# A change to a kernel

A Trainium2 kernel in raw Bass. Each change is traced through the code before it is run; then its result is given, and at the end why.

## The inputs

From the reference program:

~~~python
kernel_name = 'mk_vit_tower_postln_d1_tok_img1024_r4_32d1c8'
~~~

The reference program's inputs, by name, type and shape:

~~~text
x: float32 [16, 3, 96, 96]
L0_tok_ln1_w: float32 [768]
L0_tok_W: float32 [256, 768]
L0_tok_ln2_w: float32 [256]
L0_attn_Wq: float32 [2048, 256]
L0_attn_Wk: float32 [2048, 256]
L0_attn_Wv: float32 [2048, 256]
L0_attn_Wo: float32 [256, 2048]
L0_attn_lambda_q1: float32 [8, 128]
L0_attn_lambda_k1: float32 [8, 128]
L0_attn_lambda_q2: float32 [8, 128]
L0_attn_lambda_k2: float32 [8, 128]
L0_attn_rms_scale: float32 [256]
L0_ffn_Wg: float32 [256, 8]
L0_ffn_W1: float32 [8, 256, 352]
L0_ffn_W2: float32 [8, 256, 352]
L0_ffn_W3: float32 [8, 352, 256]
L0_ffn_Ws1: float32 [256, 704]
L0_ffn_Ws2: float32 [256, 704]
L0_ffn_Ws3: float32 [704, 256]
~~~

## The kernel

This version passes the check below. Parts that the changes do not touch are left out, as marked.

~~~python
from contextlib import ExitStack
import concourse.bass as bass
from concourse import mybir
F32 = mybir.dt.float32
F32R = mybir.dt.float32r
U32 = mybir.dt.uint32
ACT = mybir.ActivationFunctionType
ALU = mybir.AluOpType
AX_X = mybir.AxisListType.X
P = 128
IMAGES = 16
IMG_TOK = 36
TOK = IMAGES * IMG_TOK
TILES = 5
TROWS = [min(P, TOK - P * t) for t in range(TILES)]
D = 256
DC = D // P
PATCH = 768
KC = PATCH // P
HEADS = 8
HALF = TOK // 2
GRP = 2 * IMG_TOK
GRPS = HALF // GRP
UNITS = 2 * HEADS
EXPERTS = 8
SHARED0 = 64
CHUNKS = 28
SHARED_CHUNKS = 6
EPS = 1e-5
# ... lines 30 to 32 left out
def build(nc, x, tokw, consts, pe_tab, g2, wqk, wv, wo, ident_d, masks, wg, s12, s3, w12, w3, out):
    ctx = ExitStack()
    with ctx:
        def sb(name, shape, dt=F32):
            return ctx.enter_context(nc.sbuf_tensor(name, shape, dt))
        def sem(name):
            return ctx.enter_context(nc.semaphore(name))
        region = sb("region", [P, TILES * PATCH])
        xr = region[:, :].rearrange("p (t f) -> p t f", t=TILES)
        xg_raw = region[0:GRP, 0:2 * GRPS * D].rearrange("p (g d) -> p g d", d=D)
# ... lines 43 to 45 left out
        h2T = [split_region[:, i * DC * TOK:(i + 1) * DC * TOK].rearrange("p (k n) -> p k n", k=DC) for i in range(2)]
# ... lines 47 to 51 left out
        tw = sb("tw", [P, KC, D])
        tws = [sb(f"tws{i}", [P, KC, D], F32R) for i in range(2)]
        cst = sb("cst", [P, KC + 2 + 4 * HEADS])
        gam1 = cst[:, 0:KC]
        rms = cst[:, KC:KC + 2]
        lam4 = cst[:, KC + 2:KC + 2 + 4 * HEADS].rearrange("p (i j h) -> p i j h", i=2, j=2)
        ident = sb("ident", [P, P])
        ones = sb("ones", [P, P])
        pet = sb("pet", [P, TILES, D])
        g2b = sb("g2b", [P, D])
        mask_raw = sb("mask_raw", [2, GRP + HALF])
        mask = sb("mask", [2, GRP + HALF], F32R)
        bns = sb("bns", [P, TILES, 2, 6])
        mv = sb("mv", [P, TILES, 2])
        rstd = sb("rstd", [P, TILES])
        mhalf = sb("mhalf", [P, TILES])
        h = sb("h", [P, TILES, D])
        hT = [sb(f"hT{i}", [P, DC, TOK], F32R) for i in range(2)]
        xg = [sb(f"xg{i}", [GRP, 2 * GRPS, D], F32R) for i in range(2)]
        lprod = sb("lprod", [P, 2 * HEADS])
        lexp = sb("lexp", [P, 2 * HEADS])
        nlam = sb("nlam", [P, HEADS])
        qk_raw = sb("qk_raw", [P, 2, 4 * D])
        v_raw = sb("v_raw", [P, 2, 2 * D])
        o_raw = sb("o_raw", [P, 2, 2 * D])
        qks = [sb(f"qks{i}", [P, 2, 4 * D], F32R) for i in range(2)]
# ... lines 78 to 92 left out
        wgr = sb("wgr", [P, DC, EXPERTS])
        wgs = [sb(f"wgs{i}", [P, DC, EXPERTS], F32R) for i in range(2)]
# ... lines 95 to 99 left out
        prb = sb("prb", [P, TILES, 4])
        gate = sb("gate", [P, 2, TILES, EXPERTS])
        gateT = sb("gateT", [EXPERTS, TOK])
# ... lines 103 to 109 left out
        ps = ctx.enter_context(nc.psum_tensor("ps", [P, 8, 512], F32))
        h_dram = nc.dram_tensor("h_scratch", (TOK, D), F32, kind="Internal").ap()
        g_dram = nc.dram_tensor("gate_scratch", (EXPERTS * 11, TOK), F32, kind="Internal").ap()
        ld_const = sem("ld_const")
        ld_mask = sem("ld_mask")
        ld_tw = sem("ld_tw")
        h_stored = sem("h_stored")
        ld_xg = sem("ld_xg")
        g_stored = sem("g_stored")
# ... lines 119 to 125 stand in the diff
        dve_t = sem("dve_t")
        pe_z = sem("pe_z")
        stat2 = sem("stat2")
        h_part = sem("h_part")
        h_ready = sem("h_ready")
        pe_ht = sem("pe_ht")
        act_ht = sem("act_ht")
        dve_ht = sem("dve_ht")
        tw_scaled = sem("tw_scaled")
        tw_hi = sem("tw_hi")
        tw_lo = sem("tw_lo")
        xg_hi = sem("xg_hi")
        xg_lo = sem("xg_lo")
        lam_prod = sem("lam_prod")
        pe_lam = sem("pe_lam")
        lam_exp = sem("lam_exp")
        lam_part = sem("lam_part")
        lam_ready = sem("lam_ready")
        mask_ready = sem("mask_ready")
        wg_split = sem("wg_split")
# ... lines 146 to 173 left out
        hi_qk = sem("hi_qk")
        lo_qk = sem("lo_qk")
        hi_v = sem("hi_v")
        lo_v = sem("lo_v")
# ... lines 178 to 184 stand in the diff
        dve_h2t = sem("dve_h2t")
        pe_route = sem("pe_route")
        dve_small = sem("dve_small")
        act_small = sem("act_small")
        gate_ready = sem("gate_ready")
        pe_gt = sem("pe_gt")
        gt_ready = sem("gt_ready")
# ... lines 192 to 196 left out
        act_sil = sem("act_sil")
        pool_gate = sem("pool_gate")
        dve_h = sem("dve_h")
# ... lines 200 to 205 left out
        stat4 = sem("stat4")
# ... lines 207 to 209 left out
        ld_qk = [sem(f"ld_qk{i}") for i in range(2)]
# ... lines 211 to 216 left out
        def tcols(t):
            return slice(P * t, P * t + TROWS[t])
        def up_rows(c):
            return SHARED0 if c == 0 else P
        @block.sync
        def _(sp):
# ... lines 223 to 230 stand in the diff
            sp.dma_start(pet[:, 0:4, :], pe_tab[0:512, :].rearrange("(t p) d -> p t d", p=P)).then_inc(ld_const, 16)
            sp.dma_start(pet[0:64, 4, :], pe_tab[512:TOK, :]).then_inc(ld_const, 16)
            sp.dma_start(wgr[:], wg).then_inc(ld_const, 16)
            sp.dma_start(mask_raw[:], masks).then_inc(ld_mask, 16)
            sp.dma_start(qk_raw[:, 1, :], wqk[1, :, :]).then_inc(ld_qk[1], 16)
# ... lines 236 to 238 left out
            for t in range(TILES):
                sp.wait_ge(h_ready, t + 1)
# ... lines 241 to 247 left out
            def head_pair(i):
                for r in range(2):
                    hd = 2 + 2 * i + r
                    sp.wait_ge(lo_qk, 2 * i + r + 1)
                    sp.dma_start(qk_raw[:, r, :], wqk[bass.ds(hd, 1), :, :].rearrange("a p n -> p (a n)")).then_inc(ld_qk[r], 16)
                    sp.wait_ge(lo_v, 2 * i + r + 1)
                    sp.dma_start(v_raw[:, r, :], wv[bass.ds(hd, 1), :, :].rearrange("a p n -> p (a n)")).then_inc(ld_v[r], 16)
                    sp.wait_ge(lo_o, 2 * i + r + 1)
# ... lines 256 to 264 stand in the diff
                                 g_dram[bass.ds(4 * i + b, 1), :].broadcast_to([32, TOK])).then_inc(ld_g[r], 16)
            def load_w(c, r):
                sp.wait_ge(lo_12, c - 1)
# ... lines 268 to 279 stand in the diff
                load_gate(c - SHARED_CHUNKS, r4)
                load_w(c, r4 % 2)
# ... lines 282 to 286 left out
            for t in range(TILES):
                sp.wait_ge(y_done, t + 1)
                sp.dma_start(out[P * t:P * t + TROWS[t], :], h[0:TROWS[t], t, :]).then_inc(out_stored, 16)
            sp.wait_ge(out_stored, 16 * TILES)
        def mm3(o, lhs, rhs, first, last):
            nc.tensor.matmul(o, lhs[0], rhs[0], start=first, stop=False)
            nc.tensor.matmul(o, lhs[0], rhs[1], start=False, stop=False)
# ... lines 294 to 300 stand in the diff
                if t >= 2:
                    pe.wait_ge(dve_t, 2 * (t - 1))
                for k in range(KC):
                    l = nc.tensor.transpose(ps[:, 2 * (t % 2) + k // 3, P * (k % 3):P * (k % 3) + n],
                                            xr[0:n, t, P * k:P * k + P], ident[0:n, 0:n])
                    if k % 3 == 2:
                        l.then_inc(pe_t, 1)
            def token_product(t):
# ... lines 309 to 315 stand in the diff
                    l = mm3(ps[0:n, 4 + t % 2, 0:D], [a[:, k, tcols(t)] for a in xT], [a[:, k, :] for a in tws],
                            k == 0, k == KC - 1)
                l.then_inc(pe_z, 1)
            def h_transposes(t):
                n = TROWS[t]
                pe.wait_ge(h_ready, t + 1)
                if t >= 2:
                    pe.wait_ge(dve_ht, t - 1)
# ... lines 324 to 346 stand in the diff
                    else:
# ... lines 348 to 354 left out
            def scores(u, it):
# ... lines 356 to 414 left out
            def output_tiles(hd, it, tiles):
                for t in tiles:
# ... lines 417 to 427 left out
                    for k in range(DC):
# ... lines 429 to 434 stand in the diff
                    project(s + 1, it, 1)
                if 1 <= s <= UNITS:
                    attn_transpose(s, it)
                if s + 1 < UNITS:
# ... lines 439 to 449 left out
                if 1 <= s <= UNITS:
# ... lines 451 to 457 stand in the diff
                    step(4 + r, i)
            for s in range(12, 19):
                step(s)
            pe.wait_ge(dve_f, 5 * HEADS)
            for t in range(TILES):
# ... lines 463 to 466 left out
                for k in range(DC):
# ... lines 468 to 479 stand in the diff
                if v % 2 == 0:
                    pe.wait_ge(lo_12, c + 1 + 2 * it)
                if v >= 2:
                    pe.wait_ge(act_sil, v - 1 + 4 * it)
                for i in range(2):
                    if v >= 2 and i == 1:
                        pe.wait_ge(dve_h, v - 1 + 4 * it)
                    for k in range(DC):
                        l = mm3(ps[0:m, 2 * (v % 2) + i, 0:HALF], [a[:, cs, i, k, 0:m] for a in w12s],
                                [a[:, k, cols] for a in h2T], k == 0, k == DC - 1)
                    l.then_inc(pe_up, 1)
            def down(v, it=0):
                c, cs, m = v // 2, (v // 2) % 2, up_rows(v // 2)
                if v % 2 == 0:
                    pe.wait_ge(lo_3, c + 1 + 2 * it)
                pe.wait_ge(dve_hl, v + 1 + 4 * it)
                for k in range(DC):
                    l = mm3(ps[:, 4 + 2 * (v % 2) + k, 0:HALF], [a[0:m, cs, P * k:P * k + P] for a in w3s],
                            [a[0:m, v % 2, :] for a in hh], c == 0, c == CHUNKS - 1)
# ... lines 499 to 515 stand in the diff
                    down(4 + r, i)
            for v in range(52, 56):
                if v + 2 < 2 * CHUNKS:
                    up(v + 2)
# ... lines 520 to 529 left out
        def _(act):
            def copy(o, i, scale=1.0):
# ... lines 532 to 539 stand in the diff
                    act.wait_ge(pe_t, 2 * t + b + 1)
                    copy(xT[0][:, 3 * b:3 * b + 3, tcols(t)],
                         ps[:, 2 * (t % 2) + b, 0:384].rearrange("p (k n) -> p k n", k=3)[:, :, 0:n]).then_inc(act_t, 1)
            def h_hi(t):
                n = TROWS[t]
# ... lines 545 to 557 stand in the diff
            def step(s, it=0):
                if s + 1 < UNITS:
                    proj_hi(s + 1, it, 0)
                    proj_hi(s + 1, it, 1)
                if 1 <= s <= UNITS:
                    act.wait_ge(pe_pt, s + 4 * it)
                    copy(aT[0][:], ps[0:GRP, 6, 0:HALF]).then_inc(act_pt, 1)
# ... lines 565 to 570 left out
                if 1 <= s <= UNITS:
                    u = s - 1
                    for k in range(DC):
                        act.wait_ge(pe_ax, 2 * u + k + 1 + 8 * it)
                        copy(axT[0][:, k, :], ps[:, k, 0:HALF]).then_inc(act_ax, 1)
                    for e in range(DC):
                        act.wait_ge(pe_o, 2 * u + e + 1 + 8 * it)
                        copy(oT[0][:, (u // 2) % 2, e, HALF * (u % 2):HALF * (u % 2) + HALF], ps[:, 2 + e, 0:HALF],
                             rms[:, e:e + 1]).then_inc(act_hi, 1)
                        if u >= 1 and e == 0:
                            act.wait_ge(pool_sq, u + 4 * it)
# ... lines 582 to 588 stand in the diff
                if s % 2 == 0 and s < UNITS:
# ... lines 590 to 593 left out
                    copy(vs[0][:, hd % 2, :], v_raw[:, hd % 2, :]).then_inc(hi_v, 1)
                    if hd >= 2:
# ... lines 596 to 602 stand in the diff
                    step(4 + r, i)
            for s in range(12, 17):
                step(s)
            for t in range(TILES):
                n = TROWS[t]
# ... lines 608 to 615 stand in the diff
                if v >= 2:
                    act.wait_ge(dve_h, v - 1 + 4 * it)
                nc.scalar.activation(sil[0:m, v % 2, :], ps[0:m, 2 * (v % 2), 0:HALF], ACT.Silu).then_inc(act_sil, 1)
            def hidden_hi(v, it=0):
                m = up_rows(v // 2)
                act.wait_ge(dve_h, v + 1 + 4 * it)
# ... lines 622 to 636 stand in the diff
        @block.vector
        def _(dve):
            V = nc.vector
            V.memset(mhalf[:], -0.5)
            V.memset(ones[:], 1.0)
            V.memset(logit[:], 0.0)
            V.memset(ms[:], 1.0)
# ... lines 644 to 654 stand in the diff
                for b in range(2):
                    l = V.bn_stats(bns[0:n, t, b, :], xr[0:n, t, 384 * b:384 * b + 384])
                l.then_inc(stat1, 1)
                dve.wait_ge(stat1, 2 * t + 1)
# ... lines 659 to 665 stand in the diff
                n = TROWS[t]
                for b in range(2):
                    dve.wait_ge(act_t, 2 * t + b + 1)
                    c = slice(3 * b, 3 * b + 3)
                    V.tensor_tensor(xT[1][:, c, tcols(t)],
                                    ps[:, 2 * (t % 2) + b, 0:384].rearrange("p (k n) -> p k n", k=3)[:, :, 0:n],
                                    xT[0][:, c, tcols(t)].bitcast(F32), ALU.subtract).then_inc(dve_t, 1)
# ... lines 673 to 692 stand in the diff
                V.tensor_tensor(hT[1][:, :, tcols(t)],
                                ps[:, 6 + t % 2, 0:D].rearrange("p (k n) -> p k n", k=DC)[:, :, 0:n],
# ... lines 695 to 729 stand in the diff
                return a[:, :].rearrange("p (j g) -> p j g", j=2)
# ... lines 731 to 734 left out
            def subtract_max(u, it):
# ... lines 736 to 738 left out
                for j in range(2):
# ... lines 740 to 753 stand in the diff
                V.tensor_tensor(qkT[1][:, j, :], ps[:, j, 0:HALF], qkT[0][:, j, :].bitcast(F32),
                                ALU.subtract).then_inc(dve_q, 1)
            def add_tiles(hd, it, tiles):
                for t in tiles:
                    n = TROWS[t]
                    if t == 0:
                        dve.wait_ge(pool_rinv, hd + 1 + 2 * it)
                        if hd >= 1:
                            dve.wait_ge(dve_f, 5 * hd + 10 * it)
                    dve.wait_ge(pe_f, 5 * hd + t + 1 + 10 * it)
                    V.scalar_tensor_tensor(h[0:n, t, :], ps[0:n, (6, 7, 6, 7, 6)[t], 0:D], rinv[0:n, t:t + 1], h[0:n, t, :],
                                           ALU.mult, ALU.add).then_inc(dve_f, 1)
            def step(s, it=0):
# ... lines 767 to 779 left out
                if s % 2 == 1 and s >= 3:
# ... lines 781 to 786 left out
                    V.tensor_scalar(ms[0:64, 4:5], ps[0:64, 7, 4:5], c / D, EPS * c, ALU.mult, ALU.add).then_inc(dve_stat, 1)
                if 1 <= s <= UNITS:
                    for k in range(DC):
# ... lines 790 to 802 stand in the diff
                    for e in range(DC):
                        dve.wait_ge(act_o, 2 * u + e + 1 + 8 * it)
# ... lines 805 to 811 stand in the diff
                    step(4 + r, i)
            def split12_hi(c, it=0):
                m = up_rows(c)
                if c >= 2:
                    dve.wait_ge(pe_up, 4 * (c - 1) + 8 * it)
                dve.wait_ge(ld_12[c % 2], 16 * (c // 2 + 1 + it))
                V.tensor_copy(w12s[0][:, c % 2, :, :, 0:m], r12[:, c % 2, :, :, 0:m]).then_inc(hi_12, 1)
            def split3_hi(c, it=0):
                m = up_rows(c)
                if c >= 2:
                    dve.wait_ge(pe_dn, 2 * (c - 1) + 4 * it)
                dve.wait_ge(ld_3[c % 2], 16 * (c // 2 + 1 + it))
                V.tensor_copy(w3s[0][0:m, c % 2, :], r3[0:m, c % 2, :]).then_inc(hi_3, 1)
# ... lines 825 to 833 left out
            def norm_stats(t, start, done):
                n = TROWS[t]
                V.bn_stats(bns[0:n, t, 0, :], h[0:n, t, :]).then_inc(done, 1)
                dve.wait_ge(done, start + 2 * t + 1)
                V.bn_aggr(mv[0:n, t, :], bns[0:n, t, 0, :]).then_inc(done, 1)
            dve.wait_ge(dve_f, 5 * HEADS)
            for t in range(TILES):
# ... lines 841 to 847 stand in the diff
                n = TROWS[t]
                dve.wait_ge(act_h2t, t + 1)
                V.tensor_tensor(h2T[1][:, :, tcols(t)],
                                ps[:, 4 + t % 2, 0:D].rearrange("p (k n) -> p k n", k=DC)[:, :, 0:n],
                                h2T[0][:, :, tcols(t)].bitcast(F32), ALU.subtract).then_inc(dve_h2t, 1)
            def route():
                dve.wait_ge(pe_route, 1)
                dve.wait_ge(iota_ready, 1)
                V.tensor_copy(logit[:, 0:4, :], ps[:, 6, 0:32].rearrange("p (t e) -> p t e", e=EXPERTS))
                V.tensor_copy(logit[0:64, 4, :], ps[0:64, 6, 32:40]).then_inc(dve_small, 1)
# ... lines 858 to 882 left out
            def hidden(v, it=0):
                m = up_rows(v // 2)
                if v < 2 * SHARED_CHUNKS:
                    dve.wait_ge(act_sil, v + 1 + 4 * it)
                else:
                    dve.wait_ge(pool_gate, v - 2 * SHARED_CHUNKS + 1 + 4 * it)
                dve.wait_ge(pe_up, 2 * v + 2 + 8 * it)
                if v >= 2:
                    dve.wait_ge(act_h, v - 1 + 4 * it)
                    dve.wait_ge(dve_hl, v - 1 + 4 * it)
                V.tensor_tensor(hraw[0:m, v % 2, :], ps[0:m, 2 * (v % 2) + 1, 0:HALF], sil[0:m, v % 2, :],
                                ALU.mult).then_inc(dve_h, 1)
            def hidden_lo(v, it=0):
                m = up_rows(v // 2)
                dve.wait_ge(act_h, v + 1 + 4 * it)
# ... lines 898 to 923 stand in the diff
                V.tensor_copy(yT[:, k, 0:HALF], ps[:, 4 + k, 0:HALF]).then_inc(y_ready, 1)
            for t in range(TILES):
                n = TROWS[t]
                dve.wait_ge(pe_yt, t + 1)
                V.tensor_tensor(h[0:n, t, :], ps[0:n, t % 4, 0:D], h[0:n, t, :], ALU.add).then_inc(y_tok, 1)
                dve.wait_ge(y_tok, t + 1)
# ... lines 930 to 936 stand in the diff
        def _(pool):
            G = nc.gpsimd
# ... lines 939 to 971 stand in the diff
                    pool.wait_ge(hi_qk, hd + 1 + 2 * it)
                    lo(qks[1][:, hd % 2, :], qk_raw[:, hd % 2, :], qks[0][:, hd % 2, :], lo_qk)
                if s % 2 == 1 and 0 <= s - 1 < UNITS:
# ... lines 975 to 1006 left out
            def split12_lo(c, it=0):
                m = up_rows(c)
                pool.wait_ge(hi_12, c + 1 + 2 * it)
                lo(w12s[1][:, c % 2, :, :, 0:m], r12[:, c % 2, :, :, 0:m], w12s[0][:, c % 2, :, :, 0:m], lo_12)
            def split3_lo(c, it=0):
                m = up_rows(c)
                pool.wait_ge(hi_3, c + 1 + 2 * it)
                lo(w3s[1][0:m, c % 2, :], r3[0:m, c % 2, :], w3s[0][0:m, c % 2, :], lo_3)
            step(16)
            step(17)
            split12_lo(0)
# ... lines 1018 to 1024 stand in the diff
                    pool.wait_ge(act_sil, v + 1 + 4 * it)
                    if v % 2 == 0:
                        g = c - SHARED_CHUNKS
                        gate_loads(g, it)
# ... lines 1029 to 1039 stand in the diff
                ffn_step(v)
            def ffn_step8(v, i):
                c = v // 2
                cols = slice(HALF * (v % 2), HALF * (v % 2) + HALF)
                pool.wait_ge(act_sil, v + 1 + 8 * i)
                if v % 2 == 0:
# ... lines 1046 to 1061 stand in the diff
    from concourse.bass_utils import run_bass_kernel_spmd as run
    f = {k: np.asarray(v) for k, v in inputs.items()}
# ... lines 1064 to 1105 left out
~~~

## The check

Each version is built for the chip and then run in the instruction-level simulator with its race detector on. The run must end, and the outputs must be finite and agree with the reference within bounds. A version can fail by a data race, a semaphore race, a deadlock, NaN or inf, wrong values, a read of memory that it has not written, or a refusal by the build. The simulator fills memory that was never written with NaN and refuses most reads of bytes that still belong to an earlier tile.

## Change 1, to the kernel above

~~~diff
--- before.py
+++ after.py
@@ -119,7 +119,12 @@
         out_stored = sem("out_stored")
         mem_ready = sem("mem_ready")
         stat1 = sem("stat1")
-        rstd_ready = sem("rstd_ready")
+        rstd1 = sem("rstd1")
+        rstd2 = sem("rstd2")
+        rstd3 = sem("rstd3")
+        rstd4 = sem("rstd4")
+        ld_ident = sem("ld_ident")
+        eps_added = sem("eps_added")
         xn_ready = sem("xn_ready")
         pe_t = sem("pe_t")
         act_t = sem("act_t")
@@ -178,7 +183,6 @@
         hi_o = sem("hi_o")
         lo_o = sem("lo_o")
         stat3 = sem("stat3")
-        stat3a = sem("stat3a")
         h2_ready = sem("h2_ready")
         pe_h2t = sem("pe_h2t")
         act_h2t = sem("act_h2t")
@@ -223,8 +227,8 @@
             for t in range(TILES):
                 sp.dma_start(xr[0:TROWS[t], t, :], x[P * t:P * t + TROWS[t], :]).then_inc(ld_x[t], 16)
                 if t == 0:
-                    sp.dma_start(ident[:], ident_d).then_inc(ld_const, 16)
-                    sp.dma_start(cst[:], consts).then_inc(ld_const, 16)
+                    sp.dma_start(ident[:], ident_d).then_inc(ld_ident, 16)
+                    sp.dma_start(cst[:], consts).then_inc(ld_tw, 16)
                     sp.dma_start(tw[:], tokw).then_inc(ld_tw, 16)
             sp.dma_start(qk_raw[:, 0, :], wqk[0, :, :]).then_inc(ld_qk[0], 16)
             sp.dma_start(g2b[:], g2.broadcast_to([P, D])).then_inc(ld_const, 16)
@@ -256,9 +260,6 @@
                     sp.dma_start(o_raw[:, r, :], wo[bass.ds(hd, 1), :, :].rearrange("a p n -> p (a n)")).then_inc(ld_o[r], 16)
             with sp.Fori(0, HEADS // 2 - 1) as i:
                 head_pair(i)
-            sp.wait_ge(gt_ready, 1)
-            sp.dma_start(g_dram.rearrange("(e k) n -> e k n", k=11),
-                         gateT[:, :].unsqueeze(1).broadcast_to([EXPERTS, 11, TOK])).then_inc(g_stored, 16)
             def load_gate(i, r):
                 for b in range(4):
                     sp.dma_start(gates[32 * b:32 * b + 32, r, :],
@@ -268,12 +269,16 @@
                 sp.dma_start(r12[:, r, :, :, :], w12[bass.ds(c - 1, 1), :, :].rearrange("a p n -> p (a n)")).then_inc(ld_12[r], 16)
                 sp.wait_ge(lo_3, c - 1)
                 sp.dma_start(r3[:, r, :], w3[bass.ds(c - 1, 1), :, :].rearrange("a p n -> p (a n)")).then_inc(ld_3[r], 16)
-            load_w(2, 0)
+            for c in range(2, 5):
+                load_w(c, c % 2)
+            sp.wait_ge(gt_ready, 1)
+            sp.dma_start(g_dram.rearrange("(e k) n -> e k n", k=11),
+                         gateT[:, :].unsqueeze(1).broadcast_to([EXPERTS, 11, TOK])).then_inc(g_stored, 16)
+            load_w(5, 1)
             sp.wait_ge(g_stored, 16)
             for r in range(4):
                 load_gate(r, r)
-            load_w(3, 1)
-            for c in range(4, 10):
+            for c in range(6, 10):
                 load_w(c, c % 2)
             def gate_rest(c, r4):
                 sp.wait_ge(pool_gate, 2 * (c - 4 - SHARED_CHUNKS) + 2)
@@ -294,7 +299,7 @@
             return nc.tensor.matmul(o, lhs[1], rhs[0], start=False, stop=last)
         @block.tensor
         def _(pe):
-            pe.wait_ge(ld_const, 16 * 6)
+            pe.wait_ge(ld_ident, 16)
             def patch_transposes(t):
                 n = TROWS[t]
                 pe.wait_ge(xn_ready, t + 1)
@@ -309,7 +314,7 @@
                 n = TROWS[t]
                 pe.wait_ge(dve_t, 2 * (t + 1))
                 if t == 0:
-                    pe.wait_ge(tw_lo, 1)
+                    pe.wait_ge(tw_lo, 2)
                 if t >= 2:
                     pe.wait_ge(h_ready, t - 1)
                 for k in range(KC):
@@ -324,23 +329,31 @@
                 for k in range(DC):
                     l = nc.tensor.transpose(ps[:, 6 + t % 2, P * k:P * k + n], h[0:n, t, P * k:P * k + P], ident[0:n, 0:n])
                 l.then_inc(pe_ht, 1)
-            for t in range(TILES + 2):
-                if t < TILES:
-                    patch_transposes(t)
-                if 1 <= t <= TILES:
-                    token_product(t - 1)
-                if t >= 2:
-                    h_transposes(t - 2)
-            pe.wait_ge(lam_prod, 1)
-            pe.wait_ge(mem_ready, 1)
-            nc.tensor.matmul(ps[:, 0, 0:2 * HEADS], ones[:, :], lprod[:, :], start=True, stop=True).then_inc(pe_lam, 1)
+            def lambda_sums():
+                pe.wait_ge(mem_ready, 1)
+                pe.wait_ge(lam_prod, 1)
+                nc.tensor.matmul(ps[:, 7, 0:2 * HEADS], ones[:, :], lprod[:, :], start=True, stop=True).then_inc(pe_lam, 1)
+            patch_transposes(0)
+            lambda_sums()
+            patch_transposes(1)
+            token_product(0)
+            patch_transposes(2)
+            token_product(1)
+            patch_transposes(3)
+            token_product(2)
+            h_transposes(0)
+            patch_transposes(4)
+            token_product(3)
             pe.wait_ge(lam_exp, 1)
+            h_transposes(1)
+            token_product(4)
+            h_transposes(2)
             def project(u, it, j):
                 hd, hs, bank = u // 2, (u // 2) % 2, j
                 if j == 0:
                     pe.wait_ge(lo_qk, hd + 1 + 2 * it)
-                    if u == 0:
-                        pe.wait_ge(dve_ht, TILES)
+                    if u <= 1:
+                        pe.wait_ge(dve_ht, 3 if u == 0 else TILES)
                 if u >= 3:
                     if j < 2:
                         pe.wait_ge(dve_ax, 2 * (u - 3) + j + 1 + 8 * it)
@@ -429,6 +442,11 @@
                         l = mm3(ps[0:n, bank, 0:D], [a[:, hd % 2, k, tcols(t)] for a in oT],
                                 [a[:, hd % 2, k * D:k * D + D] for a in os_], k == 0, k == DC - 1)
                     l.then_inc(pe_f, 1)
+            for j in range(4):
+                project(0, 0, j)
+            h_transposes(3)
+            h_transposes(4)
+            scores(0, 0)
             def step(s, it=0):
                 if s + 1 < UNITS:
                     project(s + 1, it, 0)
@@ -451,7 +469,7 @@
                     values(s - 1, it)
                 if s + 1 < UNITS:
                     scores(s + 1, it)
-            for s in range(-1, 4):
+            for s in range(0, 4):
                 step(s)
             with pe.Fori(0, 2) as i:
                 for r in range(4):
@@ -468,12 +486,6 @@
                     l = nc.tensor.transpose(ps[:, 4 + t % 2, P * k:P * k + n], h[0:n, t, P * k:P * k + P], ident[0:n, 0:n])
                 l.then_inc(pe_h2t, 1)
             pe.wait_ge(dve_h2t, TILES)
-            pe.wait_ge(wg_split, 2)
-            for t in range(TILES):
-                for k in range(DC):
-                    l = mm3(ps[0:TROWS[t], 6, EXPERTS * t:EXPERTS * t + EXPERTS], [a[:, k, tcols(t)] for a in h2T],
-                            [a[:, k, :] for a in wgs], k == 0, k == DC - 1)
-            l.then_inc(pe_route, 1)
             def up(v, it=0):
                 c, cs, m = v // 2, (v // 2) % 2, up_rows(v // 2)
                 cols = slice(HALF * (v % 2), HALF * (v % 2) + HALF)
@@ -499,17 +511,29 @@
                 l.then_inc(pe_dn, 1)
             up(0)
             up(1)
+            pe.wait_ge(wg_split, 2)
+            for t in range(TILES):
+                for k in range(DC):
+                    l = mm3(ps[0:TROWS[t], 6, EXPERTS * t:EXPERTS * t + EXPERTS], [a[:, k, tcols(t)] for a in h2T],
+                            [a[:, k, :] for a in wgs], k == 0, k == DC - 1)
+            l.then_inc(pe_route, 1)
             up(2)
+            down(0)
+            up(3)
+            pe.wait_ge(dve_small, 1)
+            down(1)
+            up(4)
+            down(2)
+            up(5)
+            down(3)
             pe.wait_ge(gate_ready, 1)
-            for t in range(TILES):
-                l = nc.tensor.transpose(ps[0:EXPERTS, 6 + t // 3, P * (t % 3):P * (t % 3) + TROWS[t]],
+            pe.wait_ge(act_sil, 5)
+            pe.wait_ge(dve_h, 5)
+            for t in range(TILES):
+                l = nc.tensor.transpose(ps[0:EXPERTS, t // 3, P * (t % 3):P * (t % 3) + TROWS[t]],
                                         gate[0:TROWS[t], 0, t, :], ident[0:TROWS[t], 0:TROWS[t]])
             l.then_inc(pe_gt, 1)
             pe.wait_ge(gt_ready, 1)
-            down(0)
-            for v in range(1, 4):
-                up(v + 2)
-                down(v)
             with pe.Fori(0, 12) as i:
                 for r in range(4):
                     up(6 + r, i)
@@ -532,8 +556,6 @@
                 return nc.scalar.activation(o, i, ACT.Copy, scale=scale)
             act.wait_ge(tw_scaled, 1)
             copy(tws[0][:], tw[:]).then_inc(tw_hi, 1)
-            act.wait_ge(ld_qk[0], 16)
-            copy(qks[0][:, 0, :], qk_raw[:, 0, :]).then_inc(hi_qk, 1)
             def patches_hi(t):
                 n = TROWS[t]
                 for b in range(2):
@@ -545,13 +567,18 @@
                 act.wait_ge(pe_ht, t + 1)
                 copy(hT[0][:, :, tcols(t)],
                      ps[:, 6 + t % 2, 0:D].rearrange("p (k n) -> p k n", k=DC)[:, :, 0:n]).then_inc(act_ht, 1)
-            for t in range(TILES + 2):
-                if t < TILES:
-                    patches_hi(t)
-                if t >= 2:
-                    h_hi(t - 2)
+            patches_hi(0)
             act.wait_ge(pe_lam, 1)
-            nc.scalar.activation(lexp[:], ps[:, 0, 0:2 * HEADS], ACT.Exp).then_inc(lam_exp, 1)
+            nc.scalar.activation(lexp[:], ps[:, 7, 0:2 * HEADS], ACT.Exp).then_inc(lam_exp, 1)
+            patches_hi(1)
+            act.wait_ge(ld_qk[0], 16)
+            copy(qks[0][:, 0, :], qk_raw[:, 0, :]).then_inc(hi_qk, 1)
+            patches_hi(2)
+            patches_hi(3)
+            h_hi(0)
+            patches_hi(4)
+            h_hi(1)
+            h_hi(2)
             def proj_hi(u, it, j):
                 act.wait_ge(pe_q, 4 * u + j + 1 + 16 * it)
                 copy(qkT[0][:, j, :], ps[:, j, 0:HALF]).then_inc(act_q, 1)
@@ -582,7 +609,7 @@
                         nc.scalar.activation(sq[:, e, :], ps[:, 2 + e, 0:HALF], ACT.Square).then_inc(act_o, 1)
                 if s % 2 == 1 and (s + 3) // 2 < HEADS:
                     hd = (s + 3) // 2
-                    if s >= 1:
+                    if hd >= 2:
                         act.wait_ge(pe_q, 8 * (hd - 1) + 16 * it)
                     act.wait_ge(ld_qk[hd % 2], 16 * (hd // 2 + 1 + it))
                     copy(qks[0][:, hd % 2, :], qk_raw[:, hd % 2, :]).then_inc(hi_qk, 1)
@@ -596,7 +623,15 @@
                         act.wait_ge(pe_f, 5 * (hd - 1) + 10 * it)
                     act.wait_ge(ld_o[hd % 2], 16 * (hd // 2 + 1 + it))
                     copy(os_[0][:, hd % 2, :], o_raw[:, hd % 2, :]).then_inc(hi_o, 1)
-            for s in range(-1, 4):
+            for j in range(4):
+                proj_hi(0, 0, j)
+            h_hi(3)
+            h_hi(4)
+            act.wait_ge(ld_qk[1], 16)
+            copy(qks[0][:, 1, :], qk_raw[:, 1, :]).then_inc(hi_qk, 1)
+            act.wait_ge(ld_xg, 16)
+            copy(xg[0][:], xg_raw).then_inc(xg_hi, 1)
+            for s in range(0, 4):
                 step(s)
             with act.Fori(0, 2) as i:
                 for r in range(4):
@@ -608,8 +643,6 @@
                 act.wait_ge(pe_h2t, t + 1)
                 copy(h2T[0][:, :, tcols(t)],
                      ps[:, 4 + t % 2, 0:D].rearrange("p (k n) -> p k n", k=DC)[:, :, 0:n]).then_inc(act_h2t, 1)
-            act.wait_ge(dve_small, 3)
-            nc.scalar.activation(prb[:, :, 1:2], prb[:, :, 0:1], ACT.Exp).then_inc(act_small, 1)
             def silu(v, it=0):
                 m = up_rows(v // 2)
                 act.wait_ge(pe_up, 2 * v + 1 + 8 * it)
@@ -622,15 +655,16 @@
                 if v >= 2:
                     act.wait_ge(pe_dn, v - 1 + 4 * it)
                 copy(hh[0][0:m, v % 2, :], hraw[0:m, v % 2, :]).then_inc(act_h, 1)
-            silu(0)
-            for v in range(3):
-                silu(v + 1)
+            for v in range(4):
+                silu(v)
                 hidden_hi(v)
+                if v == 1:
+                    act.wait_ge(dve_small, 3)
+                    nc.scalar.activation(prb[:, :, 1:2], prb[:, :, 0:1], ACT.Exp).then_inc(act_small, 1)
             with act.Fori(0, 13) as i:
                 for r in range(4):
                     silu(4 + r, i)
-                    hidden_hi(3 + r, i)
-            hidden_hi(55)
+                    hidden_hi(4 + r, i)
             act.wait_ge(pe_dn, 2 * CHUNKS)
             for k in range(DC):
                 copy(yT[:, k, HALF:TOK], ps[:, 6 + k, 0:HALF]).then_inc(y_ready, 1)
@@ -644,11 +678,16 @@
             V.memset(mv[:], 1.0).then_inc(mem_ready, 1)
             dve.wait_ge(mem_ready, 1)
             def scale_tok_weights():
-                dve.wait_ge(ld_const, 96)
-                dve.wait_ge(ld_tw, 16)
+                dve.wait_ge(ld_tw, 32)
                 for k in range(KC):
                     l = V.tensor_scalar(tw[:, k, :], tw[:, k, :], gam1[:, k:k + 1], None, ALU.mult)
                 l.then_inc(tw_scaled, 1)
+                V.tensor_tensor(lprod[:, :].rearrange("p (i h) -> p i h", i=2), lam4[:, :, 0, :], lam4[:, :, 1, :],
+                                ALU.mult).then_inc(lam_prod, 1)
+            def tok_weights_lo():
+                dve.wait_ge(tw_hi, 1)
+                V.tensor_tensor(tws[1][:, 3:KC, :], tw[:, 3:KC, :], tws[0][:, 3:KC, :].bitcast(F32),
+                                ALU.subtract).then_inc(tw_lo, 1)
             def patch_norm(t):
                 n = TROWS[t]
                 dve.wait_ge(ld_x[t], 16)
@@ -659,7 +698,7 @@
                 V.bn_aggr(mv[0:n, t, :], bns[0:n, t, :, :].rearrange("p b s -> p (b s)")).then_inc(stat1, 1)
             def patch_apply(t):
                 n = TROWS[t]
-                dve.wait_ge(rstd_ready, t + 1)
+                dve.wait_ge(rstd1, t + 1)
                 V.tensor_scalar(xr[0:n, t, :], xr[0:n, t, :], mv[0:n, t, 0:1], rstd[0:n, t:t + 1],
                                 ALU.subtract, ALU.mult).then_inc(xn_ready, 1)
             def patches_lo(t):
@@ -673,20 +712,21 @@
             def token_stats(t):
                 n = TROWS[t]
                 dve.wait_ge(pe_z, t + 1)
-                dve.wait_ge(rstd_ready, t + 1)
                 V.bn_stats(bns[0:n, t, 0, :], ps[0:n, 4 + t % 2, 0:D]).then_inc(stat2, 1)
                 dve.wait_ge(stat2, 2 * t + 1)
                 dve.wait_ge(xn_ready, t + 1)
                 V.bn_aggr(mv[0:n, t, :], bns[0:n, t, 0, :]).then_inc(stat2, 1)
             def token_norm(t):
                 n = TROWS[t]
-                dve.wait_ge(rstd_ready, TILES + t + 1)
-                V.tensor_scalar(h[0:n, t, :], ps[0:n, 4 + t % 2, 0:D], mv[0:n, t, 0:1], rstd[0:n, t:t + 1],
-                                ALU.subtract, ALU.mult).then_inc(h_part, 1)
-                dve.wait_ge(h_part, 2 * t + 1)
-                V.tensor_tensor(h[0:n, t, :], h[0:n, t, :], g2b[0:n, :], ALU.mult).then_inc(h_part, 1)
-                dve.wait_ge(h_part, 2 * t + 2)
-                V.tensor_tensor(h[0:n, t, :], h[0:n, t, :], pet[0:n, t, :], ALU.add).then_inc(h_ready, 1)
+                if t == 0:
+                    dve.wait_ge(ld_const, 16 * 4)
+                dve.wait_ge(stat2, 2 * t + 2)
+                V.scalar_tensor_tensor(h[0:n, t, :], ps[0:n, 4 + t % 2, 0:D], mv[0:n, t, 0:1], g2b[0:n, :],
+                                       ALU.subtract, ALU.mult).then_inc(h_part, 1)
+                dve.wait_ge(h_part, t + 1)
+                dve.wait_ge(rstd2, t + 1)
+                V.scalar_tensor_tensor(h[0:n, t, :], h[0:n, t, :], rstd[0:n, t:t + 1], pet[0:n, t, :],
+                                       ALU.mult, ALU.add).then_inc(h_ready, 1)
             def h_lo(t):
                 n = TROWS[t]
                 dve.wait_ge(act_ht, t + 1)
@@ -695,35 +735,38 @@
                                 hT[0][:, :, tcols(t)].bitcast(F32), ALU.subtract).then_inc(dve_ht, 1)
             patch_norm(0)
             scale_tok_weights()
-            for t in range(1, TILES):
-                patch_norm(t)
-            for t in range(TILES):
-                patch_apply(t)
-                patches_lo(t)
-                if t >= 1:
-                    token_stats(t - 1)
-                if t >= 2:
-                    token_norm(t - 2)
-                if t >= 3:
-                    h_lo(t - 3)
-            V.tensor_tensor(lprod[:, :].rearrange("p (i h) -> p i h", i=2), lam4[:, :, 0, :], lam4[:, :, 1, :],
-                            ALU.mult).then_inc(lam_prod, 1)
-            dve.wait_ge(ld_mask, 16)
-            V.tensor_copy(mask[:], mask_raw[:]).then_inc(mask_ready, 1)
-            token_stats(TILES - 1)
-            token_norm(TILES - 2)
+            patch_apply(0)
+            patch_norm(1)
+            tok_weights_lo()
+            patch_apply(1)
+            patches_lo(0)
+            patch_norm(2)
+            patch_apply(2)
+            patches_lo(1)
+            patch_norm(3)
+            patch_apply(3)
+            token_stats(0)
+            patches_lo(2)
+            patch_norm(4)
+            patch_apply(4)
+            token_norm(0)
+            token_stats(1)
+            patches_lo(3)
+            token_norm(1)
+            h_lo(0)
+            token_stats(2)
+            patches_lo(4)
+            token_norm(2)
+            h_lo(1)
+            token_stats(3)
+            token_norm(3)
             h_lo(2)
-            token_norm(TILES - 1)
-            h_lo(3)
-            h_lo(4)
             dve.wait_ge(lam_exp, 1)
             V.tensor_tensor(nlam[:], lexp[:, HEADS:2 * HEADS], lexp[:, 0:HEADS], ALU.subtract).then_inc(lam_part, 1)
             dve.wait_ge(lam_part, 1)
             V.tensor_scalar(nlam[:], nlam[:], -LAMBDA_INIT, None, ALU.add).then_inc(lam_ready, 1)
-            dve.wait_ge(lam_ready, 1)
-            V.tensor_copy(wgs[0][:], wgr[:]).then_inc(wg_split, 1)
-            dve.wait_ge(wg_split, 1)
-            V.tensor_tensor(wgs[1][:], wgr[:], wgs[0][:].bitcast(F32), ALU.subtract).then_inc(wg_split, 1)
+            dve.wait_ge(ld_mask, 16)
+            V.tensor_copy(mask[:], mask_raw[:]).then_inc(mask_ready, 1)
             s_view = ps[0:GRP, 4:6, 0:HALF].rearrange("p j (g n) -> p j g n", g=GRPS)
             p_view = prob[:, :, :].rearrange("p (j g) n -> p j g n", j=2)
             def stats_view(a):
@@ -740,14 +783,15 @@
                     l = V.tensor_tensor(p_view[:, j, :, :], s_view[:, j, :, :],
                                         stats_view(smax)[:, j, :].unsqueeze(2).broadcast_to([GRP, GRPS, GRP]), ALU.subtract)
                 l.then_inc(dve_sub, 1)
-            def row_scale(u, it):
+            def row_sum(u, it):
                 dve.wait_ge(act_exp, u + 1 + 4 * it)
                 V.tensor_reduce(ssum[:], prob[:], AX_X, ALU.add).then_inc(dve_sum, 1)
+            def row_reciprocal(u, it):
                 dve.wait_ge(dve_sum, u + 1 + 4 * it)
                 V.reciprocal(rsum[:], ssum[:]).then_inc(dve_rec, 1)
+            def lambda_scale(u, it):
                 dve.wait_ge(dve_rec, u + 1 + 4 * it)
-                hcol = u // 2 if isinstance(it, int) else bass.ds(u // 2 + 2 * it, 1)
-                lam = nlam[0:GRP, u // 2:u // 2 + 1] if isinstance(it, int) else nlam[0:GRP, hcol]
+                lam = nlam[0:GRP, u // 2:u // 2 + 1] if isinstance(it, int) else nlam[0:GRP, bass.ds(u // 2 + 2 * it, 1)]
                 V.tensor_scalar(rsum[:, GRPS:2 * GRPS], rsum[:, GRPS:2 * GRPS], lam, None, ALU.mult).then_inc(dve_r, 1)
             def proj_lo(u, it, j):
                 dve.wait_ge(act_q, 4 * u + j + 1 + 16 * it)
@@ -790,13 +834,21 @@
                         dve.wait_ge(act_ax, 2 * (s - 1) + k + 1 + 8 * it)
                         V.tensor_tensor(axT[1][:, k, :], ps[:, k, 0:HALF], axT[0][:, k, :].bitcast(F32),
                                         ALU.subtract).then_inc(dve_ax, 1)
-                if 0 <= s < UNITS:
-                    row_scale(s, it)
-                if s >= 3:
-                    if s % 2 == 1:
-                        add_tiles((s - 3) // 2, it, (0, 1, 2))
-                    else:
-                        add_tiles((s - 4) // 2, it, (3, 4))
+                hd, tiles = ((s - 3) // 2, [0, 1, 2]) if s % 2 == 1 else ((s - 4) // 2, [3, 4])
+                adding = s >= 3
+                scaling = 0 <= s < UNITS
+                if adding:
+                    add_tiles(hd, it, tiles[0:1])
+                if scaling:
+                    row_sum(s, it)
+                if adding:
+                    add_tiles(hd, it, tiles[1:2])
+                if scaling:
+                    row_reciprocal(s, it)
+                if adding:
+                    add_tiles(hd, it, tiles[2:3])
+                if scaling:
+                    lambda_scale(s, it)
                 if 1 <= s <= UNITS:
                     u = s - 1
                     cols = slice(HALF * (u % 2), HALF * (u % 2) + HALF)
@@ -805,7 +857,22 @@
                         V.scalar_tensor_tensor(oT[1][:, (u // 2) % 2, e, cols], ps[:, 2 + e, 0:HALF], rms[:, e:e + 1],
                                                oT[0][:, (u // 2) % 2, e, cols].bitcast(F32),
                                                ALU.mult, ALU.subtract).then_inc(dve_o, 1)
-            for s in range(-1, 4):
+            proj_lo(0, 0, 0)
+            proj_lo(0, 0, 1)
+            token_stats(4)
+            token_norm(4)
+            proj_lo(0, 0, 2)
+            proj_lo(0, 0, 3)
+            h_lo(3)
+            h_lo(4)
+            dve.wait_ge(lam_ready, 1)
+            V.tensor_copy(wgs[0][:], wgr[:]).then_inc(wg_split, 1)
+            dve.wait_ge(wg_split, 1)
+            V.tensor_tensor(wgs[1][:], wgr[:], wgs[0][:].bitcast(F32), ALU.subtract).then_inc(wg_split, 1)
+            step(0)
+            dve.wait_ge(xg_hi, 1)
+            V.tensor_tensor(xg[1][:], xg_raw, xg[0][:].bitcast(F32), ALU.subtract).then_inc(xg_lo, 1)
+            for s in range(1, 4):
                 step(s)
             with dve.Fori(0, 2) as i:
                 for r in range(4):
@@ -841,7 +908,7 @@
                 norm_stats(t, 0, stat3)
             for t in range(TILES):
                 n = TROWS[t]
-                dve.wait_ge(rstd_ready, 2 * TILES + t + 1)
+                dve.wait_ge(rstd3, t + 1)
                 V.tensor_scalar(h[0:n, t, :], h[0:n, t, :], mv[0:n, t, 0:1], rstd[0:n, t:t + 1],
                                 ALU.subtract, ALU.mult).then_inc(h2_ready, 1)
             for t in range(TILES):
@@ -898,26 +965,26 @@
                 V.tensor_tensor(hh[1][0:m, v % 2, :], hraw[0:m, v % 2, :], hh[0][0:m, v % 2, :].bitcast(F32),
                                 ALU.subtract).then_inc(dve_hl, 1)
             def ffn_step(v, it=0):
-                if v < 2 * CHUNKS:
-                    hidden(v, it)
-                if v >= 1:
-                    hidden_lo(v - 1, it)
-                if v % 2 == 1:
-                    if v // 2 + 2 < CHUNKS:
-                        split12_hi(v // 2 + 2, it)
-                    if v // 2 + 1 < CHUNKS:
-                        split3_hi(v // 2 + 1, it)
+                if v % 2 == 0 and v >= 2:
+                    split3_hi(v // 2, it)
+                hidden(v, it)
+                hidden_lo(v, it)
+                if v % 2 == 1 and v // 2 + 2 < CHUNKS:
+                    split12_hi(v // 2 + 2, it)
+            ffn_step(0)
+            ffn_step(1)
             route()
-            ffn_step(0)
+            for v in range(2, 5):
+                ffn_step(v)
             dve.wait_ge(pe_gt, 1)
-            V.tensor_copy(gateT[:, 0:384], ps[0:EXPERTS, 6, 0:384])
-            V.tensor_copy(gateT[:, 384:TOK], ps[0:EXPERTS, 7, 0:192]).then_inc(gt_ready, 1)
-            for v in range(1, 2 * SHARED_CHUNKS):
+            V.tensor_copy(gateT[:, 0:384], ps[0:EXPERTS, 0, 0:384])
+            V.tensor_copy(gateT[:, 384:TOK], ps[0:EXPERTS, 1, 0:192]).then_inc(gt_ready, 1)
+            for v in range(5, 2 * SHARED_CHUNKS):
                 ffn_step(v)
             with dve.Fori(0, 10) as i:
                 for r in range(4):
                     ffn_step(2 * SHARED_CHUNKS + r, i)
-            for v in range(52, 57):
+            for v in range(52, 56):
                 ffn_step(v)
             dve.wait_ge(pe_dn, 2 * CHUNKS)
             for k in range(DC):
@@ -930,7 +997,7 @@
                 norm_stats(t, 0, stat4)
             for t in range(TILES):
                 n = TROWS[t]
-                dve.wait_ge(rstd_ready, 3 * TILES + t + 1)
+                dve.wait_ge(rstd4, t + 1)
                 V.tensor_scalar(h[0:n, t, :], h[0:n, t, :], mv[0:n, t, 0:1], rstd[0:n, t:t + 1],
                                 ALU.subtract, ALU.mult).then_inc(y_done, 1)
         @block.gpsimd
@@ -939,33 +1006,29 @@
             steps = [0]
             def lo(o, i, hi, done):
                 return G.tensor_tensor(o, i, hi.bitcast(F32), ALU.subtract).then_inc(done, 1)
-            def inv_std(t, done, start):
+            def inv_std(t, done, start, ready):
                 pool.wait_ge(done, start + 2 * t + 2)
                 n = TROWS[t]
-                G.tensor_scalar(mv[0:n, t, 1:2], mv[0:n, t, 1:2], EPS, 1.0, ALU.add, ALU.mult).then_inc(stat3a, 1)
+                G.tensor_scalar(mv[0:n, t, 1:2], mv[0:n, t, 1:2], EPS, 1.0, ALU.add, ALU.mult).then_inc(eps_added, 1)
                 steps[0] += 1
-                pool.wait_ge(stat3a, steps[0])
-                G.tensor_tensor(rstd[0:n, t:t + 1], mv[0:n, t, 1:2], mhalf[0:n, 0:1], ALU.pow).then_inc(rstd_ready, 1)
+                pool.wait_ge(eps_added, steps[0])
+                G.tensor_tensor(rstd[0:n, t:t + 1], mv[0:n, t, 1:2], mhalf[0:n, 0:1], ALU.pow).then_inc(ready, 1)
             G.iota(iota[:], pattern=[[1, EXPERTS]], base=0, channel_multiplier=0,
                    allow_small_or_imprecise_dtypes=True).then_inc(iota_ready, 1)
             pool.wait_ge(mem_ready, 1)
-            inv_std(0, stat1, 0)
+            inv_std(0, stat1, 0, rstd1)
+            inv_std(1, stat1, 0, rstd1)
             pool.wait_ge(tw_hi, 1)
-            inv_std(1, stat1, 0)
-            inv_std(2, stat1, 0)
-            inv_std(3, stat1, 0)
-            inv_std(4, stat1, 0)
-            lo(tws[1][:], tw[:], tws[0][:], tw_lo)
-            for t in range(3):
-                inv_std(t, stat2, 0)
+            lo(tws[1][:, 0:3, :], tw[:, 0:3, :], tws[0][:, 0:3, :], tw_lo)
+            inv_std(2, stat1, 0, rstd1)
+            inv_std(3, stat1, 0, rstd1)
+            inv_std(0, stat2, 0, rstd2)
+            inv_std(4, stat1, 0, rstd1)
+            inv_std(1, stat2, 0, rstd2)
             pool.wait_ge(hi_qk, 1)
             lo(qks[1][:, 0, :], qk_raw[:, 0, :], qks[0][:, 0, :], lo_qk)
-            for t in range(3, TILES):
-                inv_std(t, stat2, 0)
-            pool.wait_ge(ld_xg, 16)
-            G.tensor_copy(xg[0][:], xg_raw).then_inc(xg_hi, 1)
-            pool.wait_ge(xg_hi, 1)
-            lo(xg[1][:], xg_raw, xg[0][:], xg_lo)
+            for t in range(2, TILES):
+                inv_std(t, stat2, 0, rstd2)
             def step(s, it=0):
                 if s % 2 == 0 and (s + 2) // 2 < HEADS:
                     hd = (s + 2) // 2
@@ -1018,7 +1081,7 @@
             split12_lo(1)
             split3_lo(0)
             for t in range(TILES):
-                inv_std(t, stat3, 0)
+                inv_std(t, stat3, 0, rstd3)
             def ffn_step(v, it=0):
                 if v >= 2 * SHARED_CHUNKS:
                     c = v // 2
@@ -1029,11 +1092,10 @@
                     cols = slice(HALF * (v % 2), HALF * (v % 2) + HALF)
                     G.tensor_tensor(sil[:, v % 2, :], sil[:, v % 2, :], gates[:, (c - SHARED_CHUNKS) % 4, cols],
                                     ALU.mult).then_inc(pool_gate, 1)
-                if v % 2 == 1:
-                    if v // 2 + 2 < CHUNKS:
-                        split12_lo(v // 2 + 2, it)
-                    if v // 2 + 1 < CHUNKS:
-                        split3_lo(v // 2 + 1, it)
+                if v % 2 == 0 and v >= 2:
+                    split3_lo(v // 2, it)
+                if v % 2 == 1 and v // 2 + 2 < CHUNKS:
+                    split12_lo(v // 2 + 2, it)
             def gate_loads(g, it):
                 pool.wait_ge(ld_g[g % 4], 64 * (g // 4 + 1 + it))
             for v in range(0, 2 * SHARED_CHUNKS):
@@ -1046,16 +1108,17 @@
                     gate_loads(c - SHARED_CHUNKS, i)
                 G.tensor_tensor(sil[:, v % 2, :], sil[:, v % 2, :], gates[:, (c - SHARED_CHUNKS) % 4, cols],
                                 ALU.mult).then_inc(pool_gate, 1)
-                if v % 2 == 1:
+                if v % 2 == 0:
+                    split3_lo(c, 2 * i)
+                else:
                     split12_lo(c + 2, 2 * i)
-                    split3_lo(c + 1, 2 * i)
             with pool.Fori(0, 5) as i:
                 for r in range(8):
                     ffn_step8(2 * SHARED_CHUNKS + r, i)
             for v in range(52, 56):
                 ffn_step(v)
             for t in range(TILES):
-                inv_std(t, stat4, 0)
+                inv_std(t, stat4, 0, rstd4)
 def kernel(**inputs):
     import numpy as np
     import concourse.bacc as bacc
~~~

### Trace

1. The hunks in order.
 - Semaphores: `rstd_ready` becomes `rstd1` to `rstd4`; `stat3a` becomes `eps_added`; `ld_ident` is new.
 - SP: `ident` counts on `ld_ident`, `cst` on `ld_tw`. `load_w(2..4)` move ahead of the gate store, `load_w(5)` ahead of the gate loads.
 - PE: new prologue order; lambda sums move from bank 0 to 7; `project(0)` starts at `dve_ht` 3; routing follows `up(1)`; gate transposes move from banks 6/7 to 0/1; downs are interleaved.
 - ACT: reordered prologue, explicit head-1 `qks` and `xg[0]` copies, `silu`/`hidden_hi` paired.
 - DVE: half of `tws[1]`, a two-op `token_norm`, `xg[1]`, `row_scale` split in three, `split3_hi` moved to even v.
 - Pool: half of `tws[1]`, no xg work, `split3_lo` at even v.

2. Load counts. `ld_const` now comes from g2b, two pet pieces and wgr: 4 x 16 = 64, which `token_norm(0)` awaits as `16 * 4`. `ld_tw` has cst and tw, awaited at 32. `ld_ident` has one DMA, awaited at 16. The Trainium skill's DMA page warns that partial counts on a shared semaphore prove nothing; each wait here takes the full sum. DVE reads g2b, pet and wgr only after the 64. ACT's `rms` follows `tw_scaled`, hence `ld_tw` 32.

3. `tw_lo` is raised by Pool (chunks 0:3) and by DVE (3:KC). The only printed wait is 2, so neither alone can meet it, and the slices cover all six chunks.

4. `rstd` and `mv` reuse. Could `token_stats(t)` overwrite `mv` while Pool still reads it, now that its rstd wait is gone? It keeps `dve.wait_ge(xn_ready, t + 1)`, and `patch_apply(t)` waited `rstd1` t+1, after Pool's last read. Pool's second write of `rstd[t]` needs `stat2` 2t+2, raised after `xn_ready` t+1. Closed. Each `rstdN` rises in tile order 0..4, including Pool's order 3, 0 (`stat2`), 4.

5. `token_norm` computes (z - mean) * g2, then * rstd + pet, the same algebra. `h_part` rises once per tile and is awaited at t+1; `stat2` 2t+2 protects the mean. The first op has one PSUM input and one SBUF input, within the one-PSUM-input limit.

6. Prologue by hand.
 - DVE `patch_apply(0)` needs Pool `inv_std(0)` from `stat1` 2. `tok_weights_lo` needs ACT's first copy.
 - PE transposes tile 0, then `lambda_sums` needs `lam_prod`, already queued. ACT takes `patches_hi(0)`, then `pe_lam`.
 - `token_stats(0)` needs `pe_z` 1: `token_product(0)` needs `dve_t` 2 and `tw_lo` 2, both earlier on DVE and Pool.
 - `patch_apply(4)` needs `rstd1` 5, behind `inv_std(0, stat2)`, whose `stat2` 2 is earlier on DVE.
 - `h_lo(0)` needs `h_transposes(0)` after `token_product(2)`: `dve_t` 6 and `h_ready` 1, both earlier.
 - `patches_lo(4)` needs `patch_transposes(4)` with `dve_t` 6.
 - `h_lo(2)` needs `token_product(4)` with `dve_t` 10 and `h_ready` 3.
 - `token_norm(4)` needs `rstd2` 5; Pool's `hi_qk` wait is met by ACT before `patches_hi(2)`.
 No cycle appears.

7. Banks here. Bank 7 holds the lambda sums until `lam_exp`; PE waits for it before `h_transposes(1)`, the first other user. `project(0)` writes banks 0 to 3 after `dve_t` 10. It reads hT columns 0:288, and `dve_ht` 3 covers 384. `project(1)` waits all five tiles. `scores(0)` writes banks 4/5 after `h_transposes(4)` waited `h_ready` 5, so tile 4's bank 4 reads are over.

8. The removed `step(-1)`. ACT's four projections and the head-1 copy are written out; the guard `hd >= 2` equals the old `s >= 1`. DVE does four `proj_lo`. `ld_xg` traces to `h_ready` as far as printed, and ACT awaits it after `h_hi(4)`. DVE forms `xg[1]` after `step(0)`; PE's printed `attn_transpose` starts at s = 1. The scores and ACT exp lines are left out.

9. `row_scale` split. `row_reciprocal` still waits `dve_sum` u+1 and `lambda_scale` waits `dve_rec` u+1. Tiles keep order 0,1,2 and 3,4; the empty slice does nothing. Could `add_tiles(0)`, now ahead of `row_sum`, wait on `pool_rinv` while Pool waits `dve_r` of the same step? Pool's attention lines are left out, so this is not settled; no printed line shows the cycle.

10. FFN start. up(0), up(1), routing to bank 6, up(2), down(0) to banks 4/5, up(3), then `dve_small` 1 before down(1) writes banks 6/7. `dve_small` rises after route's second copy out of bank 6, and DVE is strict FIFO. DVE does steps 0 and 1, then route; ACT does the router exp after `hidden_hi(1)`. `split12_hi(2)` needs `pe_up` 4, given by up(0) and up(1).

11. Gate transposes in banks 0/1. up(4) uses them; PE waits `act_sil` 5 and `dve_h` 5, so both readers finished. up(6), the next writer, follows `gt_ready`. Accumulators in banks 4 to 7 stay untouched, so no `first_mm` clears them. DVE reaches `pe_gt` after step 4; its `split3_hi(2)` needs `pe_dn` 2, down(1), which PE issues earlier.

12. Weight stream. `load_w(4)` needs `lo_12` 3 (Pool step 1) and `lo_3` 3 (step 4), before `gt_ready`. `load_w(5)` needs `lo_3` 4 (step 6), whose `split3_hi(3)` needs `pe_dn` 4 and chunk 3, already loaded. Generally `lo_3` c-1 arrives at step 2c-4, and `r12` of c+1 is wanted at 2c-1. Gates load before chunk 6.

13. Trips. PE: ups 0..5 + 6..53 + 54, 55; downs 0..3 + 4..51 + 52..55. ACT: 4 + 13 x 4 = 56. DVE: 12 + 40 + 4 = 56, with `split3_hi` 1..27. At v = 12, i = 1 Pool awaits `hi_3` 6+1+4 = 11, chunk 10. Pool scales `sil` before `split3_lo`, and DVE issues `split3_hi` before awaiting `pool_gate`, so neither blocks the other.

14. `hh` slots: `hidden_hi(v)` awaits `pe_dn` v-1, and `hidden_lo` follows `act_h` v+1, so the second half inherits that wait.

15. Every printed hazard closes. The riskiest new access is the gate transposes over up(4)'s banks, closed by `pe.wait_ge(dve_h, 5)` with `act_sil` 5. The residual risk is the unseen Pool order of step 9, a possible deadlock. The forecast is a pass.

Verdict before the run: it passes the check (chance of passing: 73 in 100).

### Result

The version passed the check.

## Why change 1 passed

A near version failed with a data race:

~~~text
RaceCondition: Single-core race (core 0)
READ(mv) without proper synchronization with prior op WRITE(mv) which is DVE instruction #45, but this READ is only synchronized with DVE instructions through #44.
Prior Instruction I-3181 : DVE BNStatsAggregate wait:S[xn_ready]>=2 out=[dt.float32@mv_set+2:[[10, 128], [1, 2]]] in=[dt.float32@bns_set+12:[[60, 128], [1, 6]]]  update:S[stat2]++1
[cut]
~~~

From that version to this one:

~~~diff
--- before.py
+++ after.py
@@ -261,7 +261,4 @@
             with sp.Fori(0, HEADS // 2 - 1) as i:
                 head_pair(i)
-            sp.wait_ge(gt_ready, 1)
-            sp.dma_start(g_dram.rearrange("(e k) n -> e k n", k=11),
-                         gateT[:, :].unsqueeze(1).broadcast_to([EXPERTS, 11, TOK])).then_inc(g_stored, 16)
             def load_gate(i, r):
                 for b in range(4):
@@ -273,10 +270,14 @@
                 sp.wait_ge(lo_3, c - 1)
                 sp.dma_start(r3[:, r, :], w3[bass.ds(c - 1, 1), :, :].rearrange("a p n -> p (a n)")).then_inc(ld_3[r], 16)
-            load_w(2, 0)
+            for c in range(2, 5):
+                load_w(c, c % 2)
+            sp.wait_ge(gt_ready, 1)
+            sp.dma_start(g_dram.rearrange("(e k) n -> e k n", k=11),
+                         gateT[:, :].unsqueeze(1).broadcast_to([EXPERTS, 11, TOK])).then_inc(g_stored, 16)
+            load_w(5, 1)
             sp.wait_ge(g_stored, 16)
             for r in range(4):
                 load_gate(r, r)
-            load_w(3, 1)
-            for c in range(4, 10):
+            for c in range(6, 10):
                 load_w(c, c % 2)
             def gate_rest(c, r4):
@@ -720,4 +721,5 @@
                 if t == 0:
                     dve.wait_ge(ld_const, 16 * 4)
+                dve.wait_ge(stat2, 2 * t + 2)
                 V.scalar_tensor_tensor(h[0:n, t, :], ps[0:n, 4 + t % 2, 0:D], mv[0:n, t, 0:1], g2b[0:n, :],
                                        ALU.subtract, ALU.mult).then_inc(h_part, 1)
~~~

The most breakable place is `token_norm`. Its first operation now takes only `mv[0:n, t, 0:1]` as scalar, so it runs before the `rstd2` wait. The removed `rstd_ready` wait came through Pool, which waits `stat2` 2t+2, so it had covered that read. `dve.wait_ge(stat2, 2 * t + 2)` now covers it.

The near version lacked that line. Its message names the `bn_aggr` write of tile 1 (`mv_set+2`, `xn_ready`>=2), ordered only through the preceding DVE instruction. The reader is cut; likely it is `token_norm(1)`. Tile 0 escapes because `patch_apply(4)` waits `rstd1` 5, behind Pool's `inv_std(0, stat2, 0, rstd2)`.

The rule is in the message, and the Trainium skill's VectorE page agrees that program order does not make a read after write safe. It also says one intervening DVE operation removed the stale read: tile 1 has two, while tiles 3 and 4 have none, so there the chip would likely read stale means (not run).

The near version also put `sp.wait_ge(gt_ready, 1)` before `load_w(2, 0)`. DVE's `split12_hi(2)` in `ffn_step(1)` wants `ld_12[0]` 32, and DVE raises `gt_ready` only after step 4: likely a deadlock behind the race (not run). Loading chunks 2 to 4 first removes it.

The trace in hindsight. The forecast was right. Step 5 closed the place where the near version broke, with "`stat2` 2t+2 protects the mean", though step 15 ranked the gate transposes as riskier. Step 12 closed the other difference by placing `load_w(4)` before `gt_ready`. Step 9 left Pool's attention order open because its lines are left out; the pass settles that no deadlock occurs in the simulator. Steps 7 and 8 also lean partly on left-out lines, such as the bodies of the scores and of ACT's exp.

To carry over. When a fused operation moves a read ahead of a cross-engine wait, check that its own engine's producer is still awaited, since that wait may have been the only thing covering a same-engine read after write.
